# Chunked tanh recurrence followed by a quantised two-layer feed-forward block

A Trainium2 kernel in raw Bass, and a series of changes to it. Each change is traced through the code, then its result is given.

The sequence is cut into 64 chunks per batch row, so that 128 columns advance together through 32 steps, and 20 guess steps on PE and ScalarE supply the starting state of every chunk after the first. In `main_pass` PE alternates between banks 4 to 7 and banks 0 to 3, the vector engine adds the input projection `xw`, and ScalarE takes the tanh. `fix_step` then corrects the first 12 steps from the error at the chunk seams. The vector engine measures what is left, PE counts the partitions over tolerance, and `redo_flag` tells PE, ScalarE and the vector engine whether an exact repair pass runs. The states are then quantised in groups of 512 tokens for the first of the two matrix products, and explicit semaphores order all engines and DMAs.

## The inputs

The reference program's inputs, by name, type and shape:

~~~text
x: float32 [2, 2048, 512]
cond_1024: float32 [2, 512]
L0_cond_Wx: float32 [512, 512]
L0_cond_Wh: float32 [512, 512]
L0_cond_b: float32 [512]
L0_ffn_w1: float32 [2048, 512]
L0_ffn_b1: float32 [2048]
L0_ffn_w2: float32 [512, 2048]
L0_ffn_b2: float32 [512]
~~~

## The kernel

This version passes the check below. Parts that the changes do not touch are left out, as marked.

~~~python
from contextlib import ExitStack
import concourse.bass as bass
from concourse import mybir
ALU = mybir.AluOpType
ACT = mybir.ActivationFunctionType
F32 = mybir.dt.float32
BF16 = mybir.dt.bfloat16
F16 = mybir.dt.float16
U16 = mybir.dt.uint16
I16 = mybir.dt.int16
I32 = mybir.dt.int32
AX_X = mybir.AxisListType.X
AX_XY = mybir.AxisListType.XY
P = 128
BATCH, T, D, F = 2, 2048, 512, 2048
KT = D // P
FT = F // P
COLS = P
CHUNKS = COLS // BATCH
STEPS = T // CHUNKS
SEAM = COLS - BATCH
GUESS = 20
FIXED = 12
assert FIXED % 4 == 0 and STEPS % 2 == 0
F16_BOUND = 60000.0
LEFT_OUT = 2.0 ** -11
WH_SCALE = 256.0
SEAM_TOL = 2.0 ** -17
GTOK = 512
NTOK = BATCH * T
GROUPS = NTOK // GTOK
SLOTS_PER_GROUP = GTOK // COLS
FIRST_GROUP = (STEPS - GUESS) // SLOTS_PER_GROUP
assert FIRST_GROUP * SLOTS_PER_GROUP == STEPS - GUESS == FIXED
X_ORDER = tuple((i + FIRST_GROUP) % GROUPS for i in range(GROUPS))
KEPT, SPILL = 4, 3
LAST = 4
HELD = (8, 9, 10, 11)
PLACE = {0: 0, 1: 1, 2: 2, 3: 3, 5: 0, 6: 1, 7: 2}
SPILLED = (5, 6, 7)
TURNS = (5, 6, 7, 3, 0, 1, 2, LAST)
def tokens(g):
    return (g + FIRST_GROUP) % GROUPS
STORED_AT = {5: 0, 6: 3, 7: 0, 3: 3, 0: 0, 1: 1, 2: 2}
Q_SLOT = (0, 1, 2, 3, 6, 5, 4, 7)
AHEAD = 2
assert GROUPS == KEPT + SPILL + 1
QUARTERS = 4
PAIRS = FT // 2
ACC_RING = 4
LATE = 12
EPS = 1e-8
ROUND = 1.5 * 2.0 ** 23
ACT_MAX = 255.0
W_MIN, W_MAX = -128.0, 127.0
LOWEST = -1.0e30
BITS_UNIT = 2.0 ** -24
HQ_RING = 8
OWN = (3, 7, 11, 15)
Y_RING = KT
TOGETHER = 3
IDLE_START = 7
IDLE_STATES = (3, 1, 1)
IDLE_HIDDEN = 9
IDLE_BANK = 7
STAT_LINKS = 6
def rnn_ffn_program(nc, xT, h0T, wx, wh, bT, w1, b1T, w2, b2T, ident, yT):
    with ExitStack() as ctx:
        def sb(name, shape, dt):
            return ctx.enter_context(nc.sbuf_tensor(name, shape, dt))
        def sem(name):
            return ctx.enter_context(nc.semaphore(name))
        arena_words = (STEPS * KT * COLS + (1 + STEPS) * D + FT * GTOK
                       + HQ_RING * GTOK // 2 + GTOK)
        arena = sb("arena", [P, arena_words], F32)
        def part(at, words, dtype=F32):
            area = arena[:, at:at + words]
            return area if dtype == F32 else area.bitcast(dtype)
        xw_words = STEPS * KT * COLS
# ... lines 80 to 87 left out
        work = xw_words + (1 + STEPS) * D
        fixed_words = FIXED * KT * COLS
        fixed_flat = part(work, fixed_words)
        fixed = fixed_flat.rearrange("p (s k c) -> p s k c", k=KT, c=COLS)
# ... lines 92 to 97 left out
        guess = part(after_fixed + 3072, 512, F16).rearrange("p (a k c) -> p a k c", a=2, k=KT)
        error = guess
        idle_in = part(after_fixed + 3584, GTOK // 2, BF16)
        seam_diff = part(after_fixed + 3584, 512).rearrange("p (k c) -> p k c", k=KT)
# ... lines 102 to 111 left out
        u_own = part(rings + HQ_RING * GTOK // 2, GTOK, I16).rearrange(
            "p (r t) -> p r t", r=2)
        last_tiles = FT - len(HELD)
        last_keep = part(0, last_tiles * GTOK).rearrange("p (f t) -> p f t", f=last_tiles)
        xb = part(last_tiles * GTOK, KT * GTOK).rearrange("p (k t) -> p k t", k=KT)
# ... lines 117 to 126 left out
        def last_at(f):
            return f if f < HELD[0] else f - len(HELD)
        def last_source(f):
            return bank[:, f % 8, :] if f in HELD else last_keep[:, last_at(f), :]
        spill = nc.dram_tensor("spill", (SPILL, P, keep_words), F32, kind="Internal").ap()
        id32 = sb("id32", [P, P], F32)
        ones = sb("ones", [1, P], F32)
        b_sb = sb("b_sb", [P, KT], F32)
        b1_sb = sb("b1_sb", [P, FT], F32)
        b2_sb = sb("b2_sb", [P, KT], F32)
        w1_absmax = sb("w1_absmax", [P, FT], F32)
        w1_scale = sb("w1_scale", [P, FT], F32)
        w1_inv = sb("w1_inv", [P, FT], F32)
        w2_absmax = sb("w2_absmax", [P, KT], F32)
        w2_scale = sb("w2_scale", [P, KT], F32)
        w2_inv = sb("w2_inv", [P, KT], F32)
        slot_max = sb("slot_max", [P, 2 + STEPS], F32)
        seam_max = sb("seam_max", [P, 3], F32)
        wh_max = sb("wh_max", [P, 1], F32)
        error_max = sb("error_max", [P, 1], F32)
        stat = sb("stat", [P, 1], F32)
        stat_row = sb("stat_row", [1, 1], F32)
        seam_over = sb("seam_over", [P, 3], F32)
        ones_col = sb("ones_col", [P, 1], F32)
        redo_flag = sb("redo_flag", [1, 1], I32)
        s_in = sb("s_in", [P, 1], F32)
        s_in_inv = sb("s_in_inv", [P, 1], F32)
        s_hid = sb("s_hid", [P, 1], F32)
        s_hid_inv = sb("s_hid_inv", [P, 1], F32)
        acc_max = sb("acc_max", [P, GROUPS, FT], F32)
        acc_top = sb("acc_top", [P, FT], F32)
        s1 = sb("s1", [P, FT], F32)
        s1_inv = sb("s1_inv", [P, FT], F32)
        s1_bits = sb("s1_bits", [P, FT], F32)
        late_max = sb("late_max", [P, FT - LATE], F32)
        hid_parts = sb("hid_parts", [P, 1 + FT - LATE], F32)
        bq1 = sb("bq1", [P, FT], F32)
        t1 = sb("t1", [P, FT], F32)
# ... lines 165 to 171 left out
        bank = ctx.enter_context(nc.psum_tensor("bank", [P, 8, 512], F32))
# ... lines 173 to 247 left out
        def load_flag(engine):
            return engine.value_load(redo_flag[:, :], min_val=0, max_val=P)
        def while_seams_differ(engine, flag, repair, then=lambda: None):
            with engine.If(flag != 0):
                with engine.Fori(1, CHUNKS) as r:
                    again = load_flag(engine)
                    with engine.If(again != 0):
                        repair(r)
                then()
        block = ctx.enter_context(nc.Block())
        @block.sync
        def _(sp):
# ... lines 260 to 264 left out
            def load_x(i, par, first=False):
                if not first:
                    sp.wait_ge(x_landed[par], (i - 2) * 8 if par == 0 else (i - 1) * 8)
                nc.sync.dma_start(x_in[:, X_ORDER[i]], xT_v[X_ORDER[i]]).then_inc(x_landed[par], 16)
            def load_w(g, par, piece):
                sp.wait_ge(w_in_free, g + 1)
                nc.sync.dma_start(*piece).then_inc(w_landed[par], 16)
            def w1_piece(i, par):
                return w_in[:, par, :].rearrange("p (a d) -> p a d", a=4), w1_v[i]
# ... lines 274 to 295 left out
            for s, g in enumerate(SPILLED):
                for n in range(QUARTERS):
                    sp.wait_ge(acc_kept, ACC_RING + s * PAIRS + (n + 1) * per)
                    if s > 0:
                        sp.wait_ge(spilled[n], 16 * s)
# ... lines 301 to 303 left out
            def fetch(s, quarters):
                sp.wait_ge(relu_ready, (s + 1) * (FT - len(OWN)))
                sp.wait_ge(own_rounded, (s + 1) * len(OWN))
                for n in quarters:
                    sp.wait_ge(spilled[n], 16 * SPILL)
                    if s > 0:
                        sp.wait_ge(fetched[n], 16 * s)
                    at = PLACE[SPILLED[s]] * keep_words + n * piece
                    nc.sync.dma_start(keep_flat[:, at:at + piece],
                                      spill[s, :, n * piece:(n + 1) * piece]).then_inc(fetched[n], 16)
            def store(g):
                for d in range(KT):
                    sp.wait_ge(y_ready, Y_RING + g * KT + d + 1)
                    nc.sync.dma_start(yT_v[tokens(g), d], xb[:, d]).then_inc(y_stored[d], 16)
            def load_again(g):
                for d in range(KT):
                    sp.wait_ge(y_stored[d], g * 16)
                    nc.sync.dma_start(xb[:, d], xTk_v[tokens(g), d]).then_inc(xb_landed[d], 16)
            sp.wait_ge(acc_ready, GROUPS * PAIRS)
            for d in range(KT):
                nc.sync.dma_start(xb[:, d], xTk_v[tokens(0), d]).then_inc(xb_landed[d], 16)
# ... lines 325 to 348 left out
        def _(pe):
# ... lines 350 to 354 left out
            def idle_products(n, at, weights, source):
                for _ in range(n):
                    nc.tensor.matmul(bank[:, at, :], weights, source, start=True, stop=True)
            pe.wait_ge(idle_set, 1)
            idle_products(IDLE_START, 7, idle_in[:, 0:P], idle_in)
            def x_product(i, j, k):
                return nc.tensor.matmul(bank[:, j, :], wx_sb[:, k, j * P:(j + 1) * P],
                                        x_in[:, X_ORDER[i], k, :], start=(k == 0),
                                        stop=(k == KT - 1))
            def guess_bank(s, j):
                return bank[:, 4 + 2 * (s % 2) + j // 2, (j % 2) * COLS:(j % 2) * COLS + SEAM]
# ... lines 366 to 377 left out
            def products(n, at, state):
                for k in range(2):
                    pe.wait_ge(state_ready, n * KT + k + 1)
                    for j in range(KT):
                        nc.tensor.matmul(bank[:, at + j, 0:COLS], wh_sb[:, k, j * P:(j + 1) * P],
                                         state(k), start=(k == 0), stop=False)
                for j in range(KT):
                    for k in range(2, KT):
                        if j == 0:
                            pe.wait_ge(state_ready, n * KT + k + 1)
                        mm = nc.tensor.matmul(bank[:, at + j, 0:COLS],
                                              wh_sb[:, k, j * P:(j + 1) * P], state(k),
                                              start=False, stop=(k == KT - 1))
                    mm.then_inc(z_ready, 1)
            def main_pass(first):
                with pe.Fori(0, STEPS // 2) as half:
                    s = half * 2
                    for par in range(2):
                        if par == 1:
                            pe.wait_ge(xw_free, KT + GROUPS * KT)
                        products(first + s + par, 4 - 4 * par, lambda k: states[:, s + par, k, :])
            def fix_step(t):
                at, par = 4 * (t % 2), (t - 1) % 2
                def add(j, k):
                    return nc.tensor.matmul(bank[:, at + j, BATCH:COLS],
                                            wh_high[:, k, j * P:(j + 1) * P],
                                            error[:, par, k, 0:SEAM], start=False,
                                            stop=(k == KT - 1), skip_group_check=True)
                pe.wait_ge(fixed_laid, t)
                pe.wait_ge(error_ready, 2 * t - 1)
                for j, k in ((0, 0), (1, 0), (0, 1), (1, 1), (2, 0), (3, 0)):
                    add(j, k)
                pe.wait_ge(error_ready, 2 * t)
                for j, k in ((0, 2), (0, 3), (1, 2), (1, 3)):
                    mm = add(j, k)
                mm.then_inc(fixed_z, 1)
                for j, k in ((2, 1), (2, 2), (2, 3), (3, 1), (3, 2), (3, 3)):
                    mm = add(j, k)
                mm.then_inc(fixed_z, 1)
            for unit in range(GROUPS * KT):
# ... lines 418 to 426 left out
                else:
# ... lines 428 to 430 left out
                    for k in range(KT):
                        mm = x_product(i, j, k)
                        if k == 1 and unit == STEPS - GUESS:
                            for at in range(4, 8):
                                idle = nc.tensor.matmul(bank[:, at, 0:2 * COLS], idle_in[:, 0:P],
                                                        idle_in[:, 0:2 * COLS], start=True, stop=True)
                            idle.then_inc(bits_set, 1)
                        if k == 1 and unit > STEPS - GUESS:
# ... lines 439 to 442 left out
            def spread_stat(n, meanwhile=lambda: None):
                pe.wait_ge(stat_ready, n + 1)
                nc.tensor.transpose(bank[0:1, 0, 0:P], stat[:, :], id32[:, :]).then_inc(stat_turned, 1)
                meanwhile()
                pe.wait_ge(row_ready, n + 1)
                nc.tensor.matmul(bank[:, 1, 0:1], ones[:, :], stat_row[:, :], start=True,
                                 stop=True).then_inc(stat_spread, 1)
            def count_seams(n, width):
                pe.wait_ge(seams_judged, n + 1)
                nc.tensor.matmul(bank[0:1, 2, 0:width], ones_col[:, :], seam_over[:, 0:width],
                                 start=True, stop=True).then_inc(seams_counted, 1)
            pe.wait_ge(wh_in, 16)
            pe.wait_ge(h0_in, 16)
            pe.wait_ge(small_in, 32)
            pe.wait_ge(ones_set, 2)
            pe.wait_ge(w2_turned, 16 * KT)
            pe.wait_ge(state_ready, KT)
            main_pass(0)
            for t in range(1, FIXED + 1):
                fix_step(t)
            def keep_going(n):
                idle_products(n, IDLE_BANK, w1t[:, 0, 0:P], w1t[:, 0, 0:GTOK])
            pe.wait_ge(fixed_ready, 2 * (FIXED - 1))
            keep_going(IDLE_STATES[0])
            spread_stat(0, lambda: keep_going(IDLE_STATES[1]))
            keep_going(IDLE_STATES[2])
            count_seams(0, 3)
            pe.wait_ge(flag_ready, 1)
            def repair(r):
                pe.wait_ge(seams_moved, r)
                pe.sem_inc(repair_begun, 1)
                main_pass(r * STEPS)
                spread_stat(r)
                count_seams(r, 2)
                pe.wait_ge(flag_ready, r + 1)
                pe.sem_inc(flag_seen, 1)
            while_seams_differ(pe, load_flag(pe), repair,
                               lambda: pe.wait_ge(q_again, KT))
            def first_products(turn, slot, first=False, last=False):
                states_in = q_first if first else q[:, slot]
                if not first:
                    pe.wait_ge(q_ready, turn + KT)
                for pair in range(PAIRS):
                    pe.wait_ge(acc_kept, turn * PAIRS + pair + 1)
                    tiles = [(f, k) for f in (2 * pair, 2 * pair + 1) for k in range(KT)]
                    if first and pair == 0:
                        tiles.sort(key=lambda t: t[1])
                    for f, k in tiles:
                        if first and f == 0:
                            pe.wait_ge(q_ready, k + 1)
                        mm = nc.tensor.matmul(bank[:, f % 8, :], w1t[:, k, f * P:(f + 1) * P],
                                              states_in[:, k, :], start=(k == 0),
                                              stop=(k == KT - 1))
                        if last and f == FT - 2 and k == KT - 1:
                            mm.then_inc(half_ready, 1)
                    mm.then_inc(acc_ready, 1)
            for turn in range(4):
                first_products(turn, Q_SLOT[TURNS[turn]], first=(turn == 0))
            with pe.Fori(4, GROUPS - 1) as turn:
                first_products(turn, turn - 4)
            first_products(GROUPS - 1, Q_SLOT[LAST], last=True)
            all_kept = ACC_RING + GROUPS * PAIRS - len(HELD) // 2
            pe.wait_ge(acc_kept, all_kept - 1)
            pe.wait_ge(hid_ready, 1)
            nc.tensor.transpose(bank[0:1, 4, 0:P], s_hid[:, :], id32[:, :]).then_inc(hid_turned, 1)
            pe.wait_ge(hid_row, 1)
            nc.tensor.matmul(bank[:, 4, P:P + 1], ones[:, :], stat_row[:, 0:1], start=True,
                             stop=True).then_inc(hid_spread, 1)
            pe.wait_ge(acc_kept, all_kept)
            keep_going(IDLE_HIDDEN)
            pe.wait_ge(scales1_ready, 1)
            def second_product(g, f, d):
                return nc.tensor.matmul(bank[:, 4 + d, :], w2t[:, f, d * P:(d + 1) * P],
                                        hq[:, f % HQ_RING, :], start=(f == 0), stop=(f == FT - 1))
            def wait_hidden(g, f):
                mine = sum(o < f for o in OWN)
                if f in OWN:
                    pe.wait_ge(own_ready, g * len(OWN) + mine + 1)
                else:
                    pe.wait_ge(relu_ready, g * (FT - len(OWN)) + f - mine + 1)
            def opening_products(g):
                for f in range(2):
                    wait_hidden(g, f)
                    for d in range(KT - 1):
                        if f == 0:
# ... lines 528 to 542 left out
            def second_products(g):
                opening_products(g)
                for f in range(2, FT - TOGETHER):
                    wait_hidden(g, f)
                    for d in range(KT):
                        mm = second_product(g, f, d)
                    mm.then_inc(hq_used, 1)
                last_products(g)
# ... lines 551 to 553 left out
        def _(act):
# ... lines 555 to 558 left out
            def evacuate_tile(i, j):
                act.wait_ge(xw_acc, i * KT + j + 1)
                dst = xw_area.rearrange("p (g s k c) -> p g s k c", g=GROUPS, k=KT, c=COLS)
                nc.scalar.activation(dst[:, X_ORDER[i], :, j, :],
                                     bank[:, j, :].rearrange("p (s c) -> p s c", c=COLS),
                                     ACT.Identity, bias=b_sb[:, j:j + 1]).then_inc(xw_free, 1)
            def guess_pair(s, a):
                at = 4 + 2 * (s % 2) + a
                return bank[:, at, 0:2 * COLS].rearrange("p (k c) -> p k c", k=2)[:, :, 0:SEAM]
            def lay_guess(s):
                n = s - (STEPS - GUESS)
                if n > 2:
                    act.wait_ge(guess_ready, 2 * (n - 2) + 2)
                at = 4 + 2 * (s % 2)
                laid = bank[:, at:at + 2, 0:2 * COLS].rearrange("p a (k c) -> p a k c", k=2)
                src = xw[:, s].rearrange("p (a k) c -> p a k c", a=2)
                nc.scalar.activation(laid[:, :, :, 0:SEAM], src[:, :, :, 0:SEAM], ACT.Identity,
                                     scale=WH_SCALE).then_inc(guess_laid, 1)
            def guess_tanh(s):
                n = s - (STEPS - GUESS)
                for a in range(2):
# ... lines 580 to 585 left out
                    for j in range(2 * a, 2 * a + 2):
                        nc.scalar.activation(states[:, 0, j, BATCH:COLS], guess_pair(s, a)[:, j % 2],
                                             ACT.Tanh, scale=1.0 / WH_SCALE).then_inc(state_ready, 1)
            for unit in range(GROUPS * KT):
                i, j = unit // KT, unit % KT
# ... lines 591 to 608 left out
            def exact_tanh(n, src, dst):
                for j in range(KT):
                    act.wait_ge(sum_ready, n * KT + j + 1)
                    nc.scalar.activation(dst(j), src(j), ACT.Tanh).then_inc(state_ready, 1)
            def early_steps(first):
                with act.Fori(0, FIXED // 2) as half:
                    s = half * 2
                    for par in range(2):
                        exact_tanh(first + s + par, lambda j: fixed[:, s + par, j, :],
                                   lambda j: states[:, s + par + 1, j, :])
            def late_step(first, s, par):
                exact_tanh(first + s, lambda j: bank[:, 4 - 4 * par + j, 0:COLS],
                           lambda j: states[:, s + 1, j, :])
            def lay_fixed(t):
                at = 4 * (t % 2)
                if t > 2:
                    act.wait_ge(fixed_ready, 2 * (t - 2))
                else:
                    act.wait_ge(state_ready, (STEPS - 2 + t) * KT + KT)
                nc.scalar.activation(bank[:, at:at + KT, 0:COLS], fixed[:, t - 1], ACT.Identity,
                                     scale=WH_SCALE).then_inc(fixed_laid, 1)
            def fix_tanh(t):
                at = 4 * (t % 2)
                for a in range(2):
                    act.wait_ge(fixed_z, 2 * (t - 1) + a + 1)
                    nc.scalar.activation(fixed[:, t - 1, 2 * a:2 * a + 2, :],
                                         bank[:, at + 2 * a:at + 2 * a + 2, 0:COLS], ACT.Tanh,
                                         scale=1.0 / WH_SCALE).then_inc(fixed_ready, 1)
# ... lines 637 to 644 left out
            for t in range(1, FIXED + 1):
                fix_tanh(t)
                if t + 2 <= FIXED:
                    lay_fixed(t + 2)
            act.wait_ge(flag_ready, 1)
            def repair(r):
                early_steps(r * STEPS)
                with act.Fori(FIXED // 2, STEPS // 2) as half:
                    for par in range(2):
                        late_step(r * STEPS, half * 2 + par, par)
                act.wait_ge(flag_ready, r + 1)
                act.sem_inc(flag_seen, 1)
            while_seams_differ(act, load_flag(act), repair)
            for turn, g in enumerate(TURNS[:-1]):
# ... lines 659 to 664 left out
                for pair in range(PAIRS):
                    act.wait_ge(acc_ready, turn * PAIRS + pair + 1)
                    if turn >= 2:
                        act.wait_ge(kept_seen, (turn - 2) * PAIRS + pair + 1)
                    if staged and pair % (PAIRS // QUARTERS) == 0:
                        act.wait_ge(spilled[pair * QUARTERS // PAIRS], (staged[-1] + 1) * 16)
                    f = 2 * pair
                    nc.scalar.copy(keep[:, at, f:f + 2, :],
                                   bank[:, f % 8:f % 8 + 2, :]).then_inc(acc_kept, 1)
            for pair in range(PAIRS):
                f = 2 * pair
                if f not in HELD:
                    act.wait_ge(acc_ready, (GROUPS - 1) * PAIRS + pair + 1)
                    if f > HELD[-1]:
                        act.wait_ge(acc_seen, pair - HELD[0] // 2 + 1)
                    nc.scalar.copy(last_keep[:, last_at(f):last_at(f) + 2, :],
                                   bank[:, f % 8:f % 8 + 2, :]).then_inc(acc_kept, 1)
            act.wait_ge(scales1_ready, 1)
            def relu(g, f, src):
                act.wait_ge(hq_used, g * FT + f + 1)
                nc.scalar.activation(hidden[:, f % HQ_RING, :], src, ACT.Relu,
                                     bias=bias1[:, f:f + 1],
                                     scale=scale1[:, f:f + 1]).then_inc(relu_ready, 1)
            def scale_output(g):
                d = KT - 1
                act.wait_ge(hq_used, HQ_RING + g * FT + FT)
                act.wait_ge(y_ready, Y_RING + g * KT)
                nc.scalar.mul(y_scaled[:, :], bank[:, 4 + d, :],
                              s2_bits[:, d:d + 1]).then_inc(y_half, 1)
            def relus(g, source, fetches=None, first=False):
                for f in range(FT):
                    if f == 4 and not first:
                        scale_output(g - 1)
                    if fetches is not None and f % (FT // QUARTERS) == 0:
                        act.wait_ge(fetched[f * QUARTERS // FT], fetches * 16)
                    if f not in OWN:
                        relu(g, f, source(f))
# ... lines 702 to 709 left out
        def _(dve):
            def linked(ins, link, value):
                ins.then_inc(link, 1)
                dve.wait_ge(link, value)
            nc.vector.memset(idle_in, 0.0).then_inc(idle_set, 1)
            dve.sem_inc(w_in_free, 2)
            W_LINKS = 6
# ... lines 717 to 747 left out
            nc.vector.tensor_scalar(wh_high[:, :, :], wh_high[:, :, :], -F16_BOUND, None,
                                    ALU.max).then_inc(wh_split, 1)
            linked(nc.vector.tensor_reduce(wh_max[:, :], wh_sb[:, :, :], AX_XY, ALU.max,
                                           apply_absolute_value=True), wh_link, 2)
# ... lines 752 to 760 left out
            def add_early(n, at, s):
                for j in range(KT):
                    dve.wait_ge(z_ready, n * KT + j + 1)
                    nc.vector.tensor_tensor(fixed[:, s, j, :], bank[:, at + j, 0:COLS], xw[:, s, j, :],
                                            ALU.add).then_inc(sum_ready, 1)
            def add_late(n, at, s):
                for j in range(KT):
                    z = bank[:, at + j, 0:COLS]
                    dve.wait_ge(z_ready, n * KT + j + 1)
                    nc.vector.tensor_tensor(z, z, xw[:, s, j, :], ALU.add).then_inc(sum_ready, 1)
            def largest_of(n, s):
                dve.wait_ge(state_ready, n * KT + KT)
                nc.vector.tensor_reduce(slot_max[:, bass.ds(s, 1)], states[:, s, :, :], AX_XY, ALU.max)
            def early_steps(first, largest):
                with dve.Fori(0, FIXED // 2) as half:
                    s = half * 2
                    for par in range(2):
                        add_early(first + s + par, 4 - 4 * par, s + par)
                        if largest:
                            largest_of(first + s + par, s + par)
            def late_steps(first):
                with dve.Fori(FIXED // 2, STEPS // 2) as half:
                    s = half * 2
                    for par in range(2):
                        add_late(first + s + par, 4 - 4 * par, s + par)
                        largest_of(first + s + par, s + par)
            def first_errors():
                for a in range(2):
                    dve.wait_ge(state_ready, STEPS * KT + 2 * a + 2)
                    nc.vector.tensor_tensor(error[:, 0, 2 * a:2 * a + 2, 0:SEAM],
                                            states[:, STEPS, 2 * a:2 * a + 2, 0:SEAM],
                                            states[:, 0, 2 * a:2 * a + 2, BATCH:COLS],
                                            ALU.subtract).then_inc(error_ready, 1)
                dve.wait_ge(error_ready, 2)
                linked(nc.vector.tensor_reduce(error_max[:, :], error[:, 0, :, 0:SEAM], AX_XY, ALU.max,
                                               apply_absolute_value=True), error_link, 1)
                nc.vector.tensor_scalar(seam_max[:, 1:2], error_max[:, :], LEFT_OUT, None, ALU.mult)
            def fix_pair(t, a):
                dve.wait_ge(fixed_ready, 2 * (t - 1) + a + 1)
                nc.vector.tensor_tensor(error[:, t % 2, 2 * a:2 * a + 2, 0:SEAM],
                                        fixed[:, t - 1, 2 * a:2 * a + 2, BATCH:COLS],
                                        states[:, t, 2 * a:2 * a + 2, BATCH:COLS],
                                        ALU.subtract).then_inc(error_ready, 1)
            def fixes():
                first_errors()
                for t in range(1, FIXED):
                    for a in range(2):
                        fix_pair(t, a)
                    nc.vector.tensor_reduce(slot_max[:, t:t + 1], fixed[:, t - 1, :, :], AX_XY, ALU.max)
                    if t == 1:
                        nc.vector.tensor_reduce(slot_max[:, STEPS:STEPS + 1], states[:, STEPS, :, :],
                                                AX_XY, ALU.max)
                for a in range(2):
                    if a == 0:
                        fix_pair(FIXED, a)
                    else:
                        dve.wait_ge(fixed_ready, 2 * FIXED)
                    slot = (FIXED, STEPS + 1)[a]
                    nc.vector.tensor_reduce(slot_max[:, slot:slot + 1],
                                            fixed[:, FIXED - 1, 2 * a:2 * a + 2, :], AX_XY,
                                            ALU.max).then_inc(error_link, 1)
            def last_seam():
                dve.wait_ge(error_ready, 2 * FIXED + 2)
                nc.vector.tensor_reduce(seam_max[:, 2:3], error[:, FIXED % 2, :, 0:SEAM], AX_XY,
                                        ALU.max, apply_absolute_value=True).then_inc(error_link, 1)
            dve.wait_ge(xw_free, KT + GROUPS * KT)
            early_steps(0, False)
            late_steps(0)
            fixes()
            def largest_state():
                nc.vector.tensor_reduce(stat[:, :], slot_max[:, 1:STEPS + 2], AX_X,
                                        ALU.max).then_inc(stat_ready, 1)
            def judge_seams(width):
                nc.vector.tensor_scalar(seam_over[:, 0:width], seam_max[:, 0:width], SEAM_TOL, None,
                                        ALU.is_gt).then_inc(seams_judged, 1)
            def largest_row(n):
                dve.wait_ge(stat_turned, n + 1)
                nc.vector.tensor_reduce(stat_row[:, :], bank[0:1, 0, 0:P], AX_X,
                                        ALU.max).then_inc(row_ready, 1)
            def state_scale(n):
                dve.wait_ge(stat_spread, n + 1)
                linked(nc.vector.tensor_scalar(s_in[:, :], bank[:, 1, 0:1], EPS, 1.0 / ACT_MAX,
                                               ALU.max, ALU.mult), stat_link, n * STAT_LINKS + 1)
                linked(nc.vector.reciprocal(s_in_inv[:, :], s_in[:, :]), stat_link,
                       n * STAT_LINKS + 2)
            def raise_flag(n, width):
                dve.wait_ge(seams_counted, n + 1)
                nc.vector.tensor_reduce(redo_flag[:, :], bank[0:1, 2, 0:width], AX_X,
                                        ALU.max).then_inc(flag_ready, 1)
            def check_seams(r):
                base = r * STAT_LINKS - 4
                done = (r + 1) * (STEPS * KT) + KT
                def largest(lo, hi, i):
                    nc.vector.tensor_reduce(slot_max[:, STEPS + i:STEPS + i + 1],
                                            states[:, STEPS, lo:hi, :], AX_XY, ALU.max)
                    linked(nc.vector.tensor_tensor(seam_diff[:, lo:hi, 0:SEAM],
                                                   states[:, STEPS, lo:hi, 0:SEAM],
                                                   states[:, 0, lo:hi, BATCH:COLS], ALU.subtract),
                           stat_link, base + 2 * i + 1)
                    linked(nc.vector.tensor_reduce(seam_max[:, i:i + 1], seam_diff[:, lo:hi, 0:SEAM],
                                                   AX_XY, ALU.max, apply_absolute_value=True),
                           stat_link, base + 2 * i + 2)
                dve.wait_ge(state_ready, done - 1)
                largest(0, KT - 1, 0)
                dve.wait_ge(state_ready, done)
                largest(KT - 1, KT, 1)
                largest_state()
                judge_seams(2)
                largest_row(r)
                state_scale(r)
                raise_flag(r, 2)
                dve.wait_ge(flag_ready, r + 1)
            def group_states(g):
                at = tokens(g) * (KT * GTOK)
                if tokens(g) < FIRST_GROUP:
                    group = fixed_flat[:, at:at + KT * GTOK]
                else:
                    group = states_flat[:, at + D:at + D + KT * GTOK]
                return group.rearrange("p (s k c) -> p k s c", k=KT, c=COLS)
            def quantise_first(ready):
                for k in range(KT):
                    nc.vector.tensor_scalar(
                        q_first_ints[:, k, :].rearrange("p (s c) -> p s c", c=COLS),
                        group_states(TURNS[0])[:, k], s_in_inv[:, :], 0.0, ALU.mult,
                        ALU.max).then_inc(ready, 1)
            dve.wait_ge(error_link, 3)
            largest_state()
            fix_pair(FIXED, 1)
            largest_row(0)
            last_seam()
            dve.wait_ge(error_link, 4)
            judge_seams(3)
            state_scale(0)
            raise_flag(0, 3)
            quantise_first(q_ready)
            dve.wait_ge(flag_ready, 1)
            def repair(r):
                nc.vector.tensor_copy(states[:, 0, :, BATCH:COLS],
                                      states[:, STEPS, :, 0:SEAM]).then_inc(seams_moved, 1)
                dve.wait_ge(seams_moved, r)
                dve.sem_inc(repair_begun, 1)
                early_steps(r * STEPS, True)
                late_steps(r * STEPS)
                nc.vector.tensor_copy(fixed[:, :, :, :], states[:, 1:FIXED + 1, :, :]).then_inc(
                    fixed_copied, 1)
                dve.wait_ge(fixed_copied, r)
                check_seams(r)
                dve.sem_inc(flag_seen, 1)
            while_seams_differ(dve, load_flag(dve), repair, lambda: quantise_first(q_again))
            count = [0]
            def chain(ins):
                count[0] += 1
                linked(ins, sc_link, count[0])
            def bias_steps(b, s_inv, t):
                chain(nc.vector.tensor_tensor(t[:, :], b[:, :], s_inv[:, :], ALU.mult))
                chain(nc.vector.tensor_scalar(t[:, :], t[:, :], ROUND, None, ALU.add))
                chain(nc.vector.tensor_scalar(t[:, :], t[:, :], ROUND, None, ALU.subtract))
            def quantised_bias(bq, b, s, t):
                chain(nc.vector.tensor_tensor(t[:, :], t[:, :], s[:, :], ALU.mult))
                chain(nc.vector.tensor_tensor(t[:, :], t[:, :], b[:, :], ALU.subtract))
                chain(nc.vector.tensor_tensor(bq[:, :], b[:, :], t[:, :], ALU.add))
            def early_scales():
                chain(nc.vector.tensor_scalar(s1[:, :], w1_scale[:, :], s_in[:, :], None, ALU.mult))
                chain(nc.vector.reciprocal(s1_inv[:, :], s1[:, :]))
                chain(nc.vector.tensor_scalar(s1_bits[:, :], s1[:, :], 1.0 / BITS_UNIT, None,
                                              ALU.mult))
                bias_steps(b1_sb, s1_inv, t1)
                quantised_bias(bq1, b1_sb, s1, t1)
            def quantise(turn):
                states_of = group_states(TURNS[turn])
                for k in range(KT):
                    out = q_ints[:, Q_SLOT[TURNS[turn]], k, :].rearrange("p (s c) -> p s c", c=COLS)
                    last = nc.vector.tensor_scalar(out, states_of[:, k], s_in_inv[:, :], 0.0,
                                                   ALU.mult, ALU.max)
                last.then_inc(q_ready, 1)
            nc.vector.memset(acc_max[:, LAST, LATE:FT], LOWEST)
            for turn in range(1, AHEAD):
                quantise(turn)
            for turn, g in enumerate(TURNS):
                if turn + AHEAD < GROUPS:
                    quantise(turn + AHEAD)
                for pair in range(LATE // 2 if g == LAST else PAIRS):
                    f = 2 * pair
                    if g == LAST and f >= HELD[0]:
                        dve.wait_ge(acc_ready, turn * PAIRS + pair + 1)
                        source, seen = bank[:, f % 8:f % 8 + 2, :], acc_seen
                    else:
                        dve.wait_ge(acc_kept, ACC_RING + turn * PAIRS + pair + 1)
                        if g == LAST:
                            source = last_keep[:, last_at(f):last_at(f) + 2, :]
# ... lines 951 to 953 left out
                    nc.vector.tensor_reduce(acc_max[:, g, f:f + 2], source, AX_X,
                                            ALU.max).then_inc(seen, 1)
                if turn == GROUPS - AHEAD:
                    dve.wait_ge(b12_in, 32)
                    early_scales()
            dve.wait_ge(kept_seen, GROUPS * PAIRS - (PAIRS - HELD[0] // 2))
            dve.wait_ge(acc_seen, (LATE - HELD[0]) // 2)
            chain(nc.vector.tensor_reduce(acc_top[:, :],
                                          acc_max[:, :, :].rearrange("p g f -> p f g"), AX_X,
                                          ALU.max))
            chain(nc.vector.tensor_tensor(acc_top[:, :], acc_top[:, :], s1_bits[:, :], ALU.mult))
            chain(nc.vector.tensor_tensor(acc_top[:, :], acc_top[:, :], bq1[:, :], ALU.add))
            nc.vector.tensor_reduce(hid_parts[:, 0:1], acc_top[:, :], AX_X, ALU.max)
            for f, width in ((LATE, 2), (LATE + 2, 1), (LATE + 3, 1)):
                if f == FT - 2:
                    dve.wait_ge(half_ready, 1)
                else:
                    dve.wait_ge(acc_ready, (GROUPS - 1) * PAIRS + f // 2 + 1)
                last = nc.vector.tensor_reduce(late_max[:, f - LATE:f - LATE + width],
                                               bank[:, f % 8:f % 8 + width, :], AX_X, ALU.max)
                if f != FT - 2:
                    last.then_inc(acc_seen, 1)
            dve.wait_ge(acc_seen, PAIRS - HELD[0] // 2)
            chain(nc.vector.tensor_tensor(late_max[:, :], late_max[:, :], s1_bits[:, LATE:FT],
                                          ALU.mult))
            chain(nc.vector.tensor_tensor(hid_parts[:, 1:1 + FT - LATE], late_max[:, :],
                                          bq1[:, LATE:FT], ALU.add))
            nc.vector.tensor_reduce(s_hid[:, :], hid_parts[:, :], AX_X, ALU.max).then_inc(hid_ready, 1)
            dve.wait_ge(hid_turned, 1)
            nc.vector.tensor_reduce(stat_row[:, 0:1], bank[0:1, 4, 0:P], AX_X,
                                    ALU.max).then_inc(hid_row, 1)
            dve.wait_ge(hid_spread, 1)
            chain(nc.vector.tensor_scalar(s_hid[:, :], bank[:, 4, P:P + 1], EPS, 1.0 / ACT_MAX, ALU.max,
                                          ALU.mult))
            chain(nc.vector.reciprocal(s_hid_inv[:, :], s_hid[:, :]))
            nc.vector.tensor_scalar(scale1[:, :], s1_bits[:, :], s_hid_inv[:, :], None, ALU.mult)
            nc.vector.tensor_scalar(bias1[:, :], bq1[:, :], s_hid_inv[:, :], None,
                                    ALU.mult).then_inc(scales1_ready, 1)
            def output(g, tiles, last=False):
                for d in tiles:
                    dve.wait_ge(xb_ready, g * KT + d + 1)
                    if d == KT - 1 and not last:
                        dve.wait_ge(y_half, 1 + g + 1)
                        nc.vector.tensor_tensor(xb[:, d], y_scaled[:, :], xb[:, d],
# ... lines 998 to 1044 left out
def kernel(**inputs):
# ... lines 1046 to 1048 left out
    def steps_first(a):
        a = np.asarray(a).reshape(BATCH, CHUNKS, STEPS, D)
        return np.ascontiguousarray(a.transpose(3, 2, 1, 0).reshape(D, NTOK))
    def by_partition(a, tiles):
        return np.ascontiguousarray(np.asarray(a).reshape(tiles, P).T)
# ... lines 1054 to 1067 left out
    args = [nc.dram_tensor(name, a.shape, mybir.dt.from_np(a.dtype), kind="ExternalInput").ap()
            for name, a in arrays.items()]
    y_t = nc.dram_tensor("y_t", (D, NTOK), F32, kind="ExternalOutput").ap()
# ... lines 1071 to 1075 left out
~~~

## The check

Each version is built for the chip and then run in the instruction-level simulator with its race detector on. The run must end, and the outputs must be finite and agree with the reference within bounds. A version can fail by a data race (a PSUM bank conflict among them), a semaphore race, a deadlock, NaN or inf, wrong values, a read of memory that it has not written, or a refusal by the build. The simulator fills memory that was never written with NaN and refuses most reads of bytes that still belong to an earlier tile.

## Change 1, to the kernel above

~~~diff
--- before.py
+++ after.py
@@ -61,7 +61,7 @@
 TOGETHER = 3
 IDLE_START = 7
 IDLE_STATES = (3, 1, 1)
-IDLE_HIDDEN = 9
+IDLE_HIDDEN = (2, 9)
 IDLE_BANK = 7
 STAT_LINKS = 6
 def rnn_ffn_program(nc, xT, h0T, wx, wh, bT, w1, b1T, w2, b2T, ident, yT):
@@ -141,12 +141,12 @@
         w2_scale = sb("w2_scale", [P, KT], F32)
         w2_inv = sb("w2_inv", [P, KT], F32)
         slot_max = sb("slot_max", [P, 2 + STEPS], F32)
-        seam_max = sb("seam_max", [P, 3], F32)
+        seam_max = sb("seam_max", [P, 4], F32)
         wh_max = sb("wh_max", [P, 1], F32)
         error_max = sb("error_max", [P, 1], F32)
         stat = sb("stat", [P, 1], F32)
         stat_row = sb("stat_row", [1, 1], F32)
-        seam_over = sb("seam_over", [P, 3], F32)
+        seam_over = sb("seam_over", [P, 4], F32)
         ones_col = sb("ones_col", [P, 1], F32)
         redo_flag = sb("redo_flag", [1, 1], I32)
         s_in = sb("s_in", [P, 1], F32)
@@ -456,7 +456,6 @@
             pe.wait_ge(small_in, 32)
             pe.wait_ge(ones_set, 2)
             pe.wait_ge(w2_turned, 16 * KT)
-            pe.wait_ge(state_ready, KT)
             main_pass(0)
             for t in range(1, FIXED + 1):
                 fix_step(t)
@@ -466,7 +465,7 @@
             keep_going(IDLE_STATES[0])
             spread_stat(0, lambda: keep_going(IDLE_STATES[1]))
             keep_going(IDLE_STATES[2])
-            count_seams(0, 3)
+            count_seams(0, 4)
             pe.wait_ge(flag_ready, 1)
             def repair(r):
                 pe.wait_ge(seams_moved, r)
@@ -502,14 +501,14 @@
                 first_products(turn, turn - 4)
             first_products(GROUPS - 1, Q_SLOT[LAST], last=True)
             all_kept = ACC_RING + GROUPS * PAIRS - len(HELD) // 2
-            pe.wait_ge(acc_kept, all_kept - 1)
+            pe.wait_ge(acc_kept, all_kept)
             pe.wait_ge(hid_ready, 1)
             nc.tensor.transpose(bank[0:1, 4, 0:P], s_hid[:, :], id32[:, :]).then_inc(hid_turned, 1)
+            keep_going(IDLE_HIDDEN[0])
             pe.wait_ge(hid_row, 1)
             nc.tensor.matmul(bank[:, 4, P:P + 1], ones[:, :], stat_row[:, 0:1], start=True,
                              stop=True).then_inc(hid_spread, 1)
-            pe.wait_ge(acc_kept, all_kept)
-            keep_going(IDLE_HIDDEN)
+            keep_going(IDLE_HIDDEN[1])
             pe.wait_ge(scales1_ready, 1)
             def second_product(g, f, d):
                 return nc.tensor.matmul(bank[:, 4 + d, :], w2t[:, f, d * P:(d + 1) * P],
@@ -819,10 +818,13 @@
                     nc.vector.tensor_reduce(slot_max[:, slot:slot + 1],
                                             fixed[:, FIXED - 1, 2 * a:2 * a + 2, :], AX_XY,
                                             ALU.max).then_inc(error_link, 1)
-            def last_seam():
-                dve.wait_ge(error_ready, 2 * FIXED + 2)
-                nc.vector.tensor_reduce(seam_max[:, 2:3], error[:, FIXED % 2, :, 0:SEAM], AX_XY,
-                                        ALU.max, apply_absolute_value=True).then_inc(error_link, 1)
+                    if a == 0:
+                        last_seam(a)
+            def last_seam(a):
+                dve.wait_ge(error_ready, 2 * FIXED + a + 1)
+                nc.vector.tensor_reduce(seam_max[:, 2 + a:3 + a],
+                                        error[:, FIXED % 2, 2 * a:2 * a + 2, 0:SEAM], AX_XY, ALU.max,
+                                        apply_absolute_value=True).then_inc(error_link, 1)
             dve.wait_ge(xw_free, KT + GROUPS * KT)
             early_steps(0, False)
             late_steps(0)
@@ -869,7 +871,6 @@
                 largest_row(r)
                 state_scale(r)
                 raise_flag(r, 2)
-                dve.wait_ge(flag_ready, r + 1)
             def group_states(g):
                 at = tokens(g) * (KT * GTOK)
                 if tokens(g) < FIRST_GROUP:
@@ -883,15 +884,15 @@
                         q_first_ints[:, k, :].rearrange("p (s c) -> p s c", c=COLS),
                         group_states(TURNS[0])[:, k], s_in_inv[:, :], 0.0, ALU.mult,
                         ALU.max).then_inc(ready, 1)
-            dve.wait_ge(error_link, 3)
+            dve.wait_ge(error_link, 4)
             largest_state()
             fix_pair(FIXED, 1)
             largest_row(0)
-            last_seam()
-            dve.wait_ge(error_link, 4)
-            judge_seams(3)
+            last_seam(1)
+            dve.wait_ge(error_link, 5)
+            judge_seams(4)
             state_scale(0)
-            raise_flag(0, 3)
+            raise_flag(0, 4)
             quantise_first(q_ready)
             dve.wait_ge(flag_ready, 1)
             def repair(r):
@@ -971,9 +972,7 @@
                     dve.wait_ge(acc_ready, (GROUPS - 1) * PAIRS + f // 2 + 1)
                 last = nc.vector.tensor_reduce(late_max[:, f - LATE:f - LATE + width],
                                                bank[:, f % 8:f % 8 + width, :], AX_X, ALU.max)
-                if f != FT - 2:
-                    last.then_inc(acc_seen, 1)
-            dve.wait_ge(acc_seen, PAIRS - HELD[0] // 2)
+            chain(last)
             chain(nc.vector.tensor_tensor(late_max[:, :], late_max[:, :], s1_bits[:, LATE:FT],
                                           ALU.mult))
             chain(nc.vector.tensor_tensor(hid_parts[:, 1:1 + FT - LATE], late_max[:, :],
~~~

It splits the last seam's maximum into two columns, widens the seam count to four, adds two idle matmuls, drops one `state_ready` wait of PE and one `flag_ready` wait of DVE, and replaces the late `acc_seen` increments by a chain. Two things are to be checked: whether every `acc_seen` value ScalarE awaits is still reached, and whether `main_pass(0)` writes banks 6 and 7 only after `guess_tanh` has read them.

`act.wait_ge(acc_seen, pair - HELD[0] // 2 + 1)` asks for 3 at pair 6 and for 4 at pair 7. In the `LAST` turn the vector engine posts `acc_seen` for pairs 4 and 5, which makes 2. The reduces at `f` 12 and 15 supplied counts 3 and 4; `chain(last)` now posts `sc_link` instead, so ScalarE would starve at pair 6. That copy belongs to the last group, far behind `main_pass(0)`, so the second place is met first.

`main_pass(0)` begins with `products` at `n` = 0 and `at` = 4. It waits for `state_ready` 1 and issues the `k` = 0 matmuls into banks 4, 5, 6 and 7. The last guess step, 31, has `4 + 2 * (s % 2)` = 6: the tanhs of `j` 0 and 1 read bank 6, those of 2 and 3 read bank 7, each posting one count.

Count 1 covers only `j` = 0. The tanh of `j` = 1 may still be reading bank 6 when PE writes it. The Trainium skill's page "PSUM — Partial Sum Buffer" counts disjoint columns of one bank and quadrant as a collision, so this is a data race.

Verdict: it fails with a data race.

Result: the version failed with a data race.

~~~text
PsumBankConflict: PSUM bank conflict (core 0): PE WRITE(bank) and the earlier Activation READ(bank) both use PSUM bank 6, partitions 0-31, and nothing orders them: the earlier instruction is Activation instruction #94 and engine PE is only synchronized with Activation instructions through #93. Two engines may not access one 2048-byte PSUM bank within the same 32-partition quadrant at the same time, reads included and whether or not their bytes overlap (here partitions 0-127 on Activation and 0-127 on PE): the bank is one single-ported RAM per partition and the hardware does not arbitrate. On trn2 the NEFF runs to completion and NRT reports TRAINIUM_NC_ERROR_TYPE_PSUM_COLLISION (NRT_EXEC_COMPLETED_WITH_ERR, code 1004), a colliding read can return corrupted data and a colliding Activation or DVE write is mostly dropped; measured for every pairing of a PE write, an Activation read or write and a DVE read or write in one block, clean across quadrants and across banks. Order the two with a semaphore wait, or put them on different banks. (neuron-cc's scheduler fences such pairs, in a pass concourse does not run; Tile serializes the accesses to each PSUM bank.)
[cut]
~~~

## Change 2, to the kernel above

This one passes the check and is taken as given; a later change starts from it.

~~~diff
--- before.py
+++ after.py
@@ -141,12 +141,12 @@
         w2_scale = sb("w2_scale", [P, KT], F32)
         w2_inv = sb("w2_inv", [P, KT], F32)
         slot_max = sb("slot_max", [P, 2 + STEPS], F32)
-        seam_max = sb("seam_max", [P, 3], F32)
+        seam_max = sb("seam_max", [P, 4], F32)
         wh_max = sb("wh_max", [P, 1], F32)
         error_max = sb("error_max", [P, 1], F32)
         stat = sb("stat", [P, 1], F32)
         stat_row = sb("stat_row", [1, 1], F32)
-        seam_over = sb("seam_over", [P, 3], F32)
+        seam_over = sb("seam_over", [P, 4], F32)
         ones_col = sb("ones_col", [P, 1], F32)
         redo_flag = sb("redo_flag", [1, 1], I32)
         s_in = sb("s_in", [P, 1], F32)
@@ -819,10 +819,13 @@
                     nc.vector.tensor_reduce(slot_max[:, slot:slot + 1],
                                             fixed[:, FIXED - 1, 2 * a:2 * a + 2, :], AX_XY,
                                             ALU.max).then_inc(error_link, 1)
-            def last_seam():
-                dve.wait_ge(error_ready, 2 * FIXED + 2)
-                nc.vector.tensor_reduce(seam_max[:, 2:3], error[:, FIXED % 2, :, 0:SEAM], AX_XY,
-                                        ALU.max, apply_absolute_value=True).then_inc(error_link, 1)
+                    if a == 0:
+                        last_seam(a)
+            def last_seam(a):
+                dve.wait_ge(error_ready, 2 * FIXED + a + 1)
+                nc.vector.tensor_reduce(seam_max[:, 2 + a:3 + a],
+                                        error[:, FIXED % 2, 2 * a:2 * a + 2, 0:SEAM], AX_XY, ALU.max,
+                                        apply_absolute_value=True).then_inc(error_link, 1)
             dve.wait_ge(xw_free, KT + GROUPS * KT)
             early_steps(0, False)
             late_steps(0)
@@ -869,7 +872,6 @@
                 largest_row(r)
                 state_scale(r)
                 raise_flag(r, 2)
-                dve.wait_ge(flag_ready, r + 1)
             def group_states(g):
                 at = tokens(g) * (KT * GTOK)
                 if tokens(g) < FIRST_GROUP:
@@ -883,15 +885,15 @@
                         q_first_ints[:, k, :].rearrange("p (s c) -> p s c", c=COLS),
                         group_states(TURNS[0])[:, k], s_in_inv[:, :], 0.0, ALU.mult,
                         ALU.max).then_inc(ready, 1)
-            dve.wait_ge(error_link, 3)
+            dve.wait_ge(error_link, 4)
             largest_state()
             fix_pair(FIXED, 1)
             largest_row(0)
-            last_seam()
-            dve.wait_ge(error_link, 4)
-            judge_seams(3)
+            last_seam(1)
+            dve.wait_ge(error_link, 5)
+            judge_seams(4)
             state_scale(0)
-            raise_flag(0, 3)
+            raise_flag(0, 4)
             quantise_first(q_ready)
             dve.wait_ge(flag_ready, 1)
             def repair(r):
~~~

## Change 3, on top of change 2

~~~diff
--- before.py
+++ after.py
@@ -466,7 +466,7 @@
             keep_going(IDLE_STATES[0])
             spread_stat(0, lambda: keep_going(IDLE_STATES[1]))
             keep_going(IDLE_STATES[2])
-            count_seams(0, 3)
+            count_seams(0, 4)
             pe.wait_ge(flag_ready, 1)
             def repair(r):
                 pe.wait_ge(seams_moved, r)
~~~

It widens the matmul that counts seams after the first pass from three columns of `seam_over` to four. Two things are to be checked: whether `judge_seams(4)` has written all four columns of `seam_over` before `seams_judged` lets the matmul read them, and whether the columns of `bank[0:1, 2]` read by `raise_flag(0, 4)` are exactly those `count_seams(0, 4)` writes.

`judge_seams(4)` is one instruction: it compares `seam_max[:, 0:4]` with `SEAM_TOL`, writes `seam_over[:, 0:4]` and posts `seams_judged` when it completes. `last_seam(0)` and `last_seam(1)` fill columns 2 and 3 of `seam_max`, posting counts 3 and 5 of `error_link`, and `dve.wait_ge(error_link, 5)` stands before the judgement. `count_seams(0, 4)` waits for `seams_judged` 1, so its matmul finds all four columns of the [P, 4] tensor written.

That matmul writes `bank[0:1, 2, 0:width]` with `start=True`, so columns 0 to 3 each receive a fresh sum of at most 128 ones, inside the `max_val=P` of `load_flag`. `raise_flag(0, 4)` waits for `seams_counted` 1, posted by this matmul, and reduces the same four columns. In the version it starts from, column 3 held a leftover of the step products.

Bank 2 is free by then. Its last ScalarE reader, in `fix_tanh(12)`, posts `fixed_ready` 24; the vector engine awaited 24 before `largest_state()` posted the `stat_ready` that PE awaits in `spread_stat(0)`.

Verdict: it passes the check.

Result: the version passed the check.

## Change 4, on top of change 3

~~~diff
--- before.py
+++ after.py
@@ -61,7 +61,7 @@
 TOGETHER = 3
 IDLE_START = 7
 IDLE_STATES = (3, 1, 1)
-IDLE_HIDDEN = 9
+IDLE_HIDDEN = (2, 9)
 IDLE_BANK = 7
 STAT_LINKS = 6
 def rnn_ffn_program(nc, xT, h0T, wx, wh, bT, w1, b1T, w2, b2T, ident, yT):
@@ -502,14 +502,14 @@
                 first_products(turn, turn - 4)
             first_products(GROUPS - 1, Q_SLOT[LAST], last=True)
             all_kept = ACC_RING + GROUPS * PAIRS - len(HELD) // 2
-            pe.wait_ge(acc_kept, all_kept - 1)
+            pe.wait_ge(acc_kept, all_kept)
             pe.wait_ge(hid_ready, 1)
             nc.tensor.transpose(bank[0:1, 4, 0:P], s_hid[:, :], id32[:, :]).then_inc(hid_turned, 1)
+            keep_going(IDLE_HIDDEN[0])
             pe.wait_ge(hid_row, 1)
             nc.tensor.matmul(bank[:, 4, P:P + 1], ones[:, :], stat_row[:, 0:1], start=True,
                              stop=True).then_inc(hid_spread, 1)
-            pe.wait_ge(acc_kept, all_kept)
-            keep_going(IDLE_HIDDEN)
+            keep_going(IDLE_HIDDEN[1])
             pe.wait_ge(scales1_ready, 1)
             def second_product(g, f, d):
                 return nc.tensor.matmul(bank[:, 4 + d, :], w2t[:, f, d * P:(d + 1) * P],
~~~

It waits for the full `all_kept` count before the `s_hid` transpose and issues two idle matmuls between that transpose and the `hid_row` wait, keeping nine afterwards. Two things are to be checked: whether `acc_kept` can reach `all_kept` without anything PE issues after that wait, and whether bank 7 has no remaining reader when `keep_going(IDLE_HIDDEN[0])` writes it.

`all_kept` is 4 + 64 - 2 = 66: the ring's 4, 56 copies from seven turns, and 6 from the last group. The final two copies are pairs 6 and 7. They need `acc_ready` 63 and 64, which `first_products` posts ahead of the new wait, and `acc_seen` 3 and 4. Those come from the vector reduces at `f` 12 and 15, which need `acc_ready` 63 and 64, with `half_ready` between them, posted by PE's `f` = 14 product. Every input therefore precedes the wait on PE's queue, and 66 is reached.

Bank 7 last received the product of `f` = 15. ScalarE reads it in the copy of pair 7, which posts count 66, now awaited. The vector engine reads it in the reduce at `f` = 15, which stands before the reduce into `s_hid` that posts `hid_ready`, also awaited. Both readers are finished when `keep_going(IDLE_HIDDEN[0])` writes.

While those two idle products run, the vector engine reads `bank[0:1, 4, 0:P]`, a different bank. The write of `bank[:, 4, P:P + 1]` still waits for `hid_row`.

Verdict: it passes the check.

Result: the version passed the check.

## Change 5, on top of change 3

~~~diff
--- before.py
+++ after.py
@@ -885,7 +885,7 @@
                         q_first_ints[:, k, :].rearrange("p (s c) -> p s c", c=COLS),
                         group_states(TURNS[0])[:, k], s_in_inv[:, :], 0.0, ALU.mult,
                         ALU.max).then_inc(ready, 1)
-            dve.wait_ge(error_link, 4)
+            dve.wait_ge(error_link, 3)
             largest_state()
             fix_pair(FIXED, 1)
             largest_row(0)
~~~

It lowers the `error_link` value that the vector engine awaits before `largest_state()` from four to three. Two things are to be checked: whether every column of `slot_max[:, 1:STEPS + 2]` is complete when `largest_state()` reads it, the one at `STEPS + 1` included, and whether the later wait for five still covers both `last_seam` results that `judge_seams(4)` reads.

In the version it starts from, `error_link` is posted in this order: 1 by `first_errors`, 2 by the reduce into slot 12, 3 by `last_seam(0)`, which runs inside the loop after `a` = 0, and 4 by the reduce into slot `STEPS + 1` = 33. `largest_state()` reads `slot_max[:, 1:STEPS + 2]`, columns 1 to 33. A wait for 3 is met once `last_seam(0)` completes, and it says nothing of the reduce into column 33, which is the instruction directly before `largest_state()` on the vector queue.

Queue order does not make that read safe. The Trainium skill's page "VectorE: DVE Perf Modes" states that the drain between two vector instructions does not protect a same-engine read-after-write, and it names a semaphore or an intervening vector instruction as a remedy; here there is neither. Column 33 holds the maximum of `fixed[:, FIXED - 1, 2:4, :]`, so `stat` can miss it.

The later wait for five does hold: `last_seam(1)` posts the fifth and final count, so five needs all of them, and columns 2 and 3 of `seam_max` are complete for `judge_seams(4)`. The unordered read of `slot_max` is a data race.

Verdict: it fails with a data race.

Result: the version failed with a data race.

~~~text
RaceCondition: Single-core race (core 0)
READ(slot_max) without proper synchronization with prior op WRITE(slot_max) which is DVE instruction #255, but this READ is only synchronized with DVE instructions through #254.
Prior Instruction I-4074 : DVE TensorReduce wait:S[fixed_ready]>=24 out=[dt.float32@slot_max_set+33:[[34, 128], [1, 1]]] in=[dt.float32@arena_set+39168:[[44032, 128], [128, 2], [1, 128]]] op=AluOpType.max axis=AxisListType.XY  update:S[error_link]++1
Current Instruction I-4076 : DVE TensorReduce wait:S[error_link]>=3 out=[dt.float32@stat_set:[[1, 128], [1, 1]]] in=[dt.float32@slot_max_set+1:[[34, 128], [1, 33]]] op=AluOpType.max axis=AxisListType.X  update:S[stat_ready]++1
~~~
